# A change to a kernel

A Trainium2 kernel in raw Bass. Each change is traced through the code before it is run; then its result is given, and at the end why.

## The inputs

From the reference program:

~~~python
kernel_name = 'mk_xattn_ffn_d2_seqx_r4_9d0046'
~~~

The reference program's inputs, by name, type and shape:

~~~text
x: float32 [2, 512, 1024]
ctx_4096: float32 [2, 1024, 1024]
L0_xattn_wq: float32 [1024, 1024]
L0_xattn_wk: float32 [256, 1024]
L0_xattn_wv: float32 [256, 1024]
L0_xattn_wo: float32 [1024, 1024]
L0_xattn_ln_w: float32 [1024]
L0_ffn_W_base: float32 [1024, 1024]
L0_ffn_b_base: float32 [1024]
L0_ffn_W_router: float32 [8, 1024]
L0_ffn_A: float32 [8, 16, 1024]
L0_ffn_B: float32 [8, 1024, 16]
L1_xattn_Wq: float32 [1024, 4096]
L1_xattn_Wk: float32 [1024, 512]
L1_xattn_Wv: float32 [1024, 512]
L1_xattn_Wo: float32 [4096, 1024]
L1_ffn_A_w: float32 [512, 1024]
L1_ffn_B_w: float32 [1024, 512]
L1_ffn_Wq_w: float32 [16, 1024]
L1_ffn_keys: float32 [64, 16]
~~~

## The kernel

This version passes the check below. Parts that the changes do not touch are left out, as marked.

~~~python
from contextlib import ExitStack
import concourse.bass as bass
from concourse import mybir
F32 = mybir.dt.float32
F32R = mybir.dt.float32r
ALU = mybir.AluOpType
ACT = mybir.ActivationFunctionType
X = mybir.AxisListType.X
ds = bass.ds
P = 128
B, T, D = 2, 512, 1024
S = 1024
DC = D // P
TT = T // P
H0, KV0, HD0 = 32, 8, 32
R0 = H0 // KV0
H1, KV1, HD1 = 32, 4, 128
R1 = H1 // KV1
S1 = S + T
C0, C1 = S // P, S1 // P
# ... lines 21 to 27 left out
SCALE1 = 1.0 / float(HD1) ** 0.5
# ... lines 29 to 35 left out
G_KV0, G_Q0, G_WO0, G_K1, G_A0, G_BASE, G_B0, G_V1 = 0, 8, 16, 24, 32, 33, 41, 42
G_KV1, G_WO1, G_Z, G_BW = 50, 58, 90, 98
NG = 102
# ... lines 39 to 41 left out
UT = C0 // 2
GT = R0 * UT
# ... lines 44 to 46 left out
A_KV0, A_Q0, A_WO0, A_K1, A_BASE, A_V1, A_KV1, A_WO1, A_BW = 0, 8, 16, 24, 32, 40, 48, 56, 88
F_KV0, F_WO0, F_K1, F_BASE, F_V1, F_KV1, F_WO1, F_BW = 0, 1, 2, 3, 4, 5, 6, 10
V_KV0, V_Q0, V_K1, V_V1, V_KV1 = 0, 8, 16, 24, 32
NACC = 96
# ... lines 51 to 55 left out
STAGE = ([SLOT_C, SLOT_C + 1, SLOT_E, SLOT_E + 1]
         + [SLOT_S, SLOT_S + 1, SLOT_E, SLOT_E + 1, SLOT_V, SLOT_V + 1, SLOT_C, SLOT_C + 1] * 2
         + [SLOT_A + i for i in range(4)] + [SLOT_F + i for i in range(4)])
NST = len(STAGE)
ST_K0, ST_K1, ST_V1, ST_KV1 = 0, 4, 12, 20
PT1 = 3
NPT = 3
NUSED = 4
KVL = 8 * 16
# ... lines 65 to 68 left out
def block_program(nc, x_in, ctxT, w_kv0, w_kv1, wq0, wo0, lnw, wbase, bbase, a0, b0, wr0,
                  wq1, wo1, aw, bw, wr1, keysT, out):
    ctx = ExitStack()
    with ctx:
        def sb(name, shape, dt, stack=ctx):
            return stack.enter_context(nc.sbuf_tensor(name, shape, dt))
        def sem(name):
            return ctx.enter_context(nc.semaphore(name))
        k0s = nc.dram_tensor("k0s", [B, 2, KV0 * HD0, S], F32).ap()
        k1s = nc.dram_tensor("k1s", [B, 2, KV1, P, S1], F32).ap()
        sum0s = nc.dram_tensor("sum0s", [B, KV0, R0 * T], F32).ap()
        inv0s = nc.dram_tensor("inv0s", [B, KV0, R0 * T], F32).ap()
        v1s = nc.dram_tensor("v1s", [B, 2, C1, P, KV1 * HD1], F32).ap()
# ... lines 82 to 119 left out
        nmh, nml = ah[0:R0, 0, :], al[0:R0, 0, :]
# ... lines 121 to 127 left out
        with ExitStack() as part:
            v0h = sb("v0h", [P, C0, KV0 * HD0], F32R, part)
            v0l = sb("v0l", [P, C0, KV0 * HD0], F32R, part)
            with ExitStack() as inner:
                ch = sb("ch", [P, DC, S], F32R, inner)
                cl = sb("cl", [P, DC, S], F32R, inner)
                craw = sb("craw", [P, 2, S], F32, inner)
# ... lines 135 to 144 left out
        with ExitStack() as part:
            e1 = sb("e1", [P, 2 * TT, S1], F32, part)
            ph1 = sb("ph1", [P, PT1, T], F32R, part)
            pl1 = sb("pl1", [P, PT1, T], F32R, part)
            k1h = sb("k1h", [P, S1], F32R, part)
            k1l = sb("k1l", [P, S1], F32R, part)
            v1h = sb("v1h", [P, C1, P], F32R, part)
            v1l = sb("v1l", [P, C1, P], F32R, part)
            q1h = sb("q1h", [P, 2, T], F32R, part)
            q1l = sb("q1l", [P, 2, T], F32R, part)
# ... lines 155 to 167 left out
        ps = ctx.enter_context(nc.psum_tensor("ps", [P, 8, 512], F32))
        TB1 = (3, 4, 5)
        PVB, QB = 6, 7
# ... lines 171 to 182 left out
        ctx_landed = [sem(f"ctx_landed{i}") for i in range(2)]
        ctx_hi = sem("ctx_hi")
        ctx_lo = sem("ctx_lo")
        g_landed = [sem(f"g_landed{i}") for i in range(2)]
        g_hi = sem("g_hi")
        g_lo = sem("g_lo")
# ... lines 189 to 196 left out
        acc_evac = sem("acc_evac")
# ... lines 198 to 203 left out
        xt_lo = sem("xt_lo")
        qt_done = sem("qt_done")
        qt_hi = sem("qt_hi")
# ... lines 207 to 213 stand in the diff
        s0_ready = sem("s0_ready")
        mx0_done = sem("mx0_done")
        nm_turned = sem("nm_turned")
        nm_hi = sem("nm_hi")
# ... lines 218 to 230 left out
        s_ready = sem("s_ready")
# ... lines 232 to 239 left out
        p_used = sem("p_used")
# ... lines 241 to 253 left out
        def tile1(b, h, j, t):
            return b * NTILE + h * (R1 * TT) + (j * TT + t)
        def chunk1(b, h, j, c):
            return b * NCHUNK + h * (R1 * C1) + (j * C1 + c)
# ... lines 258 to 267 left out
        def item_bank(g, k):
            return SB0 + (g * NI0 + k) % 2
# ... lines 270 to 280 left out
        def early0(n):
            if n < 2 * GT:
                return [(0, n)]
            if n == 2 * GT + 1:
                return [(0, 2 * GT)]
            if n == 2 * GT + 3:
                return [(1, 0)]
            return [(1, n - 2 * GT - 4)] if n > 2 * GT + 4 else []
        def sum0_count(b, g, j):
            return b * (H0 * 8) + (g * R0 + j) // 2 * 16 + 32
        def head1(b, h, j):
# ... lines 292 to 297 stand in the diff
            else:
                eng.wait_ge(g_used, G(b, w_last) + w_extra)
        def stored(b, i):
            slot = STAGE[i]
            return st_done[slot], b * (STAGE.count(slot) * 32) + STAGE[:i + 1].count(slot) * 32
        def wait_slot(eng, b, i):
            if STAGE[i] in STAGE[:i]:
                semaphore, count = stored(b, i)
# ... lines 306 to 311 stand in the diff
                k = slot - SLOT_C
                return craw[:, k, 0:T].bitcast(F32R), craw[:, k, T:2 * T].bitcast(F32R)
            if slot < SLOT_V:
                k = 2 * (slot - SLOT_E)
                return stx[:, k, :], stx[:, k + 1, :]
            if slot < SLOT_A:
                k = 2 * (slot - SLOT_V)
                room = v0l[:, :, :].rearrange("p (s a) n -> p s (a n)", s=4)
# ... lines 320 to 326 stand in the diff
        def _(sp):
            def wait(semaphore, value):
                sp.wait_ge(semaphore, value)
                sp.sem_inc(sp_steps, 1)
            sp.dma_start(lnw_sb[:, :], lnw).then_inc(const_dma, 16)
            sp.dma_start(wr0_raw[:, :, :], wr0.rearrange("(c p) e -> p c e", p=P)).then_inc(const_dma, 16)
            sp.dma_start(wr1_raw[:, :, :], wr1.rearrange("(c p) e -> p c e", p=P)).then_inc(const_dma, 16)
            sp.dma_start(keys_sb[:, :], keysT).then_inc(const_dma, 16)
            sp.sem_inc(out_stored, 16)
# ... lines 336 to 343 stand in the diff
                    sp.dma_start(qraw[:, :, :], src).then_inc(q_landed, 16)
                def rows(w, c, lo=0, n=D):
                    return w[c * P:(c + 1) * P, lo:lo + n]
                def wq0_tile(g):
# ... lines 348 to 360 stand in the diff
                def store(i, acc, dst_h, dst_l):
                    wait(acc_evac, b * NACC + (acc + 2))
                    high, low = stage(i)
                    sp.dma_start(dst_h, high.bitcast(F32)).then_inc(st_done[STAGE[i]], 16)
                    sp.dma_start(dst_l, low.bitcast(F32)).then_inc(st_done[STAGE[i]], 16)
                def wait_stores(first, last):
                    for slot in sorted(set(STAGE[first:last])):
                        wait(*stored(b, max(i for i in range(first, last) if STAGE[i] == slot)))
                def k0_dst(part, i):
                    return k0s[ds(b, 1), part, (i // 2) * P:(i // 2 + 1) * P, (i % 2) * T:(i % 2 + 1) * T].rearrange("a p s -> p (a s)")
                def k1_dst(part, h, s0):
                    return k1s[ds(b, 1), part, h, :, s0:s0 + T].rearrange("a p s -> p (a s)")
# ... lines 373 to 380 left out
                def pack_k(g):
                    for r in range(3):
                        sp.dma_start(kp[r * HD0:(r + 1) * HD0, g % 3, :].bitcast(F32),
                                     k0s[ds(b, 1), r // 2, g * HD0:(g + 1) * HD0, :].rearrange("a p s -> p (a s)")).then_inc(k_packed[g % 2], 16)
# ... lines 385 to 388 left out
                def pack_max(g):
                    wait(mx0_done, item0(b, g, 2 * GT) + (4 if g + 1 < KV0 else 3))
                    for r, row in ((0, nmh), (1, nml)):
                        sp.dma_start(qp[NK0 + r:NK0 + r + 1, g % 2, :, :].bitcast(F32), row.bitcast(F32)).then_inc(m_packed[g % 2], 16)
                def store_sum(g, j):
                    wait(low0_out, head0(b, g, j) + 1)
                    sp.dma_start(sum0s[ds(b, 1), g, j * T:(j + 1) * T], low0[VW - 1:VW, j % 2, :]).then_inc(sum0_stored[j % 2], 16)
                def load_sums(g):
                    wait(sum0_stored[0], sum0_count(b, g, 2))
                    wait(sum0_stored[1], sum0_count(b, g, 3))
                    sp.dma_start(sum0[:, :], sum0s[ds(b, 1), g, :].rearrange("a (p n) -> (a p) n", p=P)).then_inc(sum0_landed, 16)
                def store_inverses(g):
                    wait(inv0_done, b * KV0 + g + 1)
                    sp.dma_start(inv0s[ds(b, 1), g, :].rearrange("a (p n) -> (a p) n", p=P), inv0[:, :]).then_inc(inv0_stored, 16)
                def load_inverses(g):
                    wait(inv0_stored, b * (KV0 * 16) + (g + 1) * 16)
                    if g > 0:
                        wait(act0_done, b * KV0 + g)
                    for j in range(R0):
                        sp.dma_start(rb0[j * HD0:(j + 1) * HD0, :],
                                     inv0s[ds(b, 1), g, j * T:(j + 1) * T].to_broadcast([HD0, T])).then_inc(rb0_landed, 16)
                wait_stores(ST_K0, ST_K1)
                wait(acc_evac, b * NACC + (A_KV0 + 9))
                pack_k(0)
                pack_k(1)
                wait(acc_evac, b * NACC + (A_Q0 + 2))
# ... lines 415 to 417 left out
                wait(acc_evac, b * NACC + (A_Q0 + 3))
# ... lines 419 to 425 left out
                wait(acc_evac, b * NACC + (A_Q0 + 9))
                def next_q(g, j):
                    if g + 2 < KV0:
                        wait(st_ready, tile0(b, g, j, UT - 1) + 1)
                        pack_q(g + 2, j)
                for g in range(KV0):
                    more, later = g + 1 < KV0, g + 2 < KV0
                    if g > 0:
                        next_q(g - 1, 3)
                    if later:
                        if g > 0:
                            wait(st_ready, tile0(b, g, 0, 0))
                        pack_k(g + 2)
                    if g > 0:
                        store_sum(g - 1, 2)
                    next_q(g, 0)
                    if g > 0:
# ... lines 443 to 455 stand in the diff
                    store_sum(g, 1)
                store_sum(KV0 - 1, 2)
                store_sum(KV0 - 1, 3)
                load_sums(KV0 - 1)
                store_inverses(KV0 - 1)
                load_inverses(KV0 - 1)
                wait(pv0_done, tile0(b, KV0 - 1, R0 - 1, UT - 1) + 1)
                load_ctx(1, 0)
                load_ctx(1, 1)
                sp.dma_start(bias_sb[:, :], bbase.rearrange("(a d) -> a d", a=1).to_broadcast([P, D])).then_inc(bias_landed, 16)
# ... lines 466 to 471 left out
                for c in range(1, DC):
                    load_g(G_K1 + c, rows(w_kv1, c, 0, 512), 512)
                load_g(G_A0, a0.rearrange("(c p) n -> p c n", p=P))
                load_g(G_BASE, rows(wbase, 0))
                for i in range(8):
                    store(ST_K1 + i, A_K1 + i, k1_dst(0, i // 2, (i % 2) * T), k1_dst(1, i // 2, (i % 2) * T))
                    if i == 3:
                        load_g(G_BASE + 1, rows(wbase, 1))
                for c in range(2, DC):
                    load_g(G_BASE + c, rows(wbase, c))
                load_g(G_B0, b0)
                for c in range(DC):
# ... lines 484 to 534 stand in the diff
            sp.wait_ge(out_stored, B * (TT * 16) + 16)
        @block.tensor
        def _(pe):
# ... lines 538 to 542 left out
            pe.sem_inc(p_used, NUSED)
            pe.sem_inc(qt_done, 1)
            pe.wait_ge(const_ready, 3)
            for b in range(B):
                def wait_acc(n):
                    pe.wait_ge(acc_evac, b * NACC + (n + 1))
                def gemm(w0, extra, acc, chunks, before=None):
                    n = len(chunks)
                    for c in range(n):
                        s = (w0 + c) % 2
                        for wait in chunks[c][0]:
                            wait()
                        pe.wait_ge(g_lo, G(b, w0 + c) + extra)
# ... lines 556 to 565 left out
                def evacuated(n, extra=0):
                    def wait(k):
                        pe.wait_ge(acc_evac, b * NACC + extra + (n + k + 2))
                    return wait
# ... lines 570 to 577 left out
                def ctx_chunk(pas, c):
                    return [lambda: pe.wait_ge(ctx_lo, b * (2 * DC) + (pas * DC + c + 1))]
# ... lines 580 to 590 left out
                def split_x(p):
                    def wait(c):
                        pe.wait_ge(xt_lo, b * (4 * DC) + (p * DC + c + 1))
                    return wait
# ... lines 595 to 606 left out
                def turn_max0(g):
                    pe.wait_ge(mx0_done, item0(b, g, 2 * GT) + 1)
# ... lines 609 to 611 left out
                    tr.then_inc(nm_turned, 1)
# ... lines 613 to 618 left out
                for g in range(KV0):
                    pe.wait_ge(g_lo, G(b, G_Q0 + g))
# ... lines 621 to 626 left out
                            mm.then_inc(g_used, 1)
                        if g >= 2:
                            stream0(early0((g - 2) * DC + c))
# ... lines 630 to 637 stand in the diff
                    if cs[-1] == DC - 1:
                        mm.then_inc(qt_done, 1)
                def transpose_p(bank, e, c, exps):
# ... lines 641 to 645 left out
                def broadcast_rinv(bank, src, ready, count, u):
# ... lines 647 to 650 left out
                def scores0(g, j, u):
# ... lines 652 to 654 left out
                    pe.wait_ge(exp0_done, n + GT + 1)
# ... lines 656 to 660 left out
                def pv0(g, j, u):
# ... lines 662 to 668 left out
                    else:
                        pe.wait_ge(exp0_done, tile0(b, g, j, u) + (GT + 3))
# ... lines 671 to 699 left out
                def split_act(i, extra=0):
                    return [lambda: pe.wait_ge(a_lo, b * NA + extra + (i + 1))]
# ... lines 702 to 718 left out
                pe.wait_ge(g_lo, G(b, G_A0))
# ... lines 720 to 747 left out
                def kv1_bank(c, s, k):
                    if k < 4:
                        w = slice(k * P, (k + 1) * P)
                        return [(ps[:, k, :], gh[:, s, w], gl[:, s, w], xh[:, c, :], xl[:, c, :], True, True)]
                    w = slice((k - 4) * P, (k - 3) * P)
# ... lines 753 to 760 stand in the diff
                        w = slice(t * P, (t + 1) * P)
                        for k in range(3):
                            m = slice(k * 512, (k + 1) * 512)
                            mm = mm3(ps[:, s_bank(j, t) + k, :], q1h[:, j % 2, w], q1l[:, j % 2, w], k1h[:, m], k1l[:, m], True, True)
# ... lines 765 to 803 stand in the diff
                                broadcast_rinv(QB, lambda i: rinv[:, j % 2, i, 0:1].to_broadcast([P, P]), rinv_done, unit1(b, h, j) + 1, unit1(b, h, j))
                    for step in pending:
                        pv1(*step)
                    def output1_read(k):
                        if k == PVB:
                            pe.wait_ge(act_done, unit1(b, h, R1 - 1) + 2)
                    gemm(G_WO1, h * DC, A_WO1, [(split_act(X_WO1 + c, h * R1), ring_bank) for c in range(R1)], output1_read)
                transpose_x(3)
                router(3)
                for c in range(DC):
                    s = (G_Z + c) % 2
                    pe.wait_ge(g_lo, G(b, G_Z + c))
# ... lines 816 to 834 left out
        def _(sc):
            def hi(o, i, scale=1.0):
                return sc.activation(o, i, ACT.Copy, scale=scale)
            sc.sem_inc(e_done, 2)
            sc.sem_inc(rb_done, 1)
            sc.sem_inc(exp0_done, GT + 2)
            sc.wait_ge(const_dma, 16 * 4)
            sc.wait_ge(dve_c, 3)
            hi(wrh[:, :, RC0:RC0 + E0], wr0_raw[:, :, :]).then_inc(const_hi, 1)
            hi(wrh[:, :, 0:RD1], wr1_raw[:, :, :]).then_inc(const_hi, 1)
            for b in range(B):
                def g_split(w, extra=0, slots=0):
                    sc.wait_ge(g_landed[w % 2], b * (NG * 8) + slots + (w // 2 + 1) * 16)
                    sc.wait_ge(g_used, G(b, w - 2) + extra)
                    n = cols_of(w)
                    hi(gh[:, w % 2, 0:n], graw[:, w % 2, 0:n]).then_inc(g_hi, 1)
                def q_split(u):
                    sc.wait_ge(q_landed, u * 16 + 16)
                    sc.wait_ge(qt_done, u + 1)
                    hi(qwh[:, :, :], qraw[:, :, :]).then_inc(q_hi, 1)
                def a_split(c, w, extra=0):
                    sc.wait_ge(g_used, G(b, w - 2) + extra)
                    hi(ah[:, c % 2, :], act[:, c, :]).then_inc(a_hi, 1)
                def evac(k, o, phase, w_last):
                    wait_bank(sc, b, phase, k, w_last)
                    hi(o, ps[:, k, :]).then_inc(ev_hi, 1)
                def xt_split(p):
                    for c in range(DC):
                        sc.wait_ge(xt_ready, b * (4 * DC) + (p * DC + c + 1))
                        hi(xh[:, c, :], ps[:, c, :], lnw_sb[:, c:c + 1] if p == 0 else 1.0).then_inc(xt_hi, 1)
                def ctx_split(pas, c):
                    sc.wait_ge(ctx_landed[c % 2], b * (2 * DC * 8) + (pas * DC // 2 + c // 2 + 1) * 16)
                    hi(ch[:, c, :], craw[:, c % 2, :]).then_inc(ctx_hi, 1)
                for c in range(DC):
                    g_split(G_KV0 + c)
                    ctx_split(0, c)
                g_split(G_Q0)
                for k in range(8):
# ... lines 873 to 889 stand in the diff
                def exp0(g, j, u):
                    n = tile0(b, g, j, u)
                    k = st_bank(u)
                    s = ps[:, k:k + 2, :].rearrange("p a n -> p (a n)")
                    sc.wait_ge(st_ready, n + 1)
                    if u < UT - 1:
# ... lines 896 to 899 left out
                        if m >= RP0:
                            last = m - RP0
                            sc.wait_ge(pv0_done, b * NT0 + (last // (UT - 1) * UT + last % (UT - 1) + 1))
                        sc.activation(ph0[:, m % RP0, :], s, ACT.Exp).then_inc(exp0_done, 1)
                    else:
                        if g * R0 + j >= 2:
                            sc.wait_ge(pv0_done, tile0(b, g, j, u) - 2 * UT + 1)
                        sc.activation(ex[:, j % 2, :], s, ACT.Exp).then_inc(exp0_done, 1)
                def low_out0(g, j):
                    sc.wait_ge(pv0_done, tile0(b, g, j, UT - 1) + 1)
                    sc.wait_ge(sum0_stored[j % 2], sum0_count(b, g, j) - 16)
                    sc.copy(low0[VR:VW, j % 2, :], ps[VR:VW, OB0[j % 2], :]).then_inc(low0_out, 1)
                def p_split(n, bank, o, slot, slots):
                    sc.wait_ge(t_ready, n + 1)
                    sc.wait_ge(p_used, n + (1 + NUSED - slots))
                    hi(o[:, slot, :], ps[:, bank, :]).then_inc(p_hi, 1)
                def copy_rb(u, o, bank):
                    sc.wait_ge(rb_ready, u + 1)
                    sc.wait_ge(act_done, u + 1)
# ... lines 919 to 931 stand in the diff
                low_out0(KV0 - 1, R0 - 1)
                for c in range(2, DC):
                    g_split(G_WO0 + c)
# ... lines 935 to 956 left out
                sc.wait_ge(*stored(b, ST_K1))
# ... lines 958 to 962 left out
                    wait_slot(sc, b, ST_V1 + k)
                    evac(k, stage(ST_V1 + k)[0], F_V1, G_V1 + 7)
                g_split(G_KV1 + 1)
# ... lines 966 to 971 stand in the diff
                for h in range(KV1):
                    def exp1(j, t):
                        sc.wait_ge(mx_done, tile1(b, h, j, t) + 1)
                        k = s_bank(j, t)
                        sc.activation(e1[:, (j % 2) * TT + t, :], ps[:, k:k + 3, :].rearrange("p a n -> p (a n)"),
# ... lines 977 to 998 stand in the diff
                            if j == R1 - 1 and t < 2:
                                g_split(G_WO1 + t, h * DC, h * (DC * 8))
                                sc.wait_ge(act_done, unit1(b, h, t) + 2)
                                a_split(t, G_WO1 + t, h * DC)
                    for c in range(2, R1):
                        g_split(G_WO1 + c, h * DC, h * (DC * 8))
                        sc.wait_ge(act_done, unit1(b, h, c) + 2)
                        a_split(c, G_WO1 + c, h * DC)
# ... lines 1007 to 1026 left out
        def _(po):
            po.sem_inc(g_lo, 2)
            po.sem_inc(q_lo, 1)
            po.sem_inc(lo0_pool, NACC)
# ... lines 1031 to 1035 left out
            for b in range(B):
                def lo(o, i, h):
                    return po.tensor_tensor(o, i, h.bitcast(F32), ALU.subtract)
                def g_split(w, extra=0):
                    po.wait_ge(g_hi, b * NG + extra + (w + 1))
                    n = cols_of(w)
                    s = w % 2
                    lo(gl[:, s, 0:n], graw[:, s, 0:n], gh[:, s, 0:n]).then_inc(g_lo, 1)
                def q_split(u):
                    po.wait_ge(q_hi, u + 1)
                    lo(qwl[:, :, :], qraw[:, :, :], qwh[:, :, :]).then_inc(q_lo, 1)
# ... lines 1047 to 1049 left out
                def ctx_split(pas, c):
                    po.wait_ge(ctx_hi, b * (2 * DC) + (pas * DC + c + 1))
                    lo(cl[:, c, :], craw[:, c % 2, :], ch[:, c, :]).then_inc(ctx_lo, 1)
# ... lines 1053 to 1057 left out
                def lay_values(g):
# ... lines 1059 to 1064 left out
                    po.tensor_tensor(vx[:, g % 2, :, 0:HD0], v0h[:, C0 - 2:C0, own].bitcast(F32), v0l[:, C0 - 2:C0, own].bitcast(F32), ALU.add).then_inc(vw_ready, 1)
# ... lines 1066 to 1069 left out
                po.wait_ge(g_lo, G(b, G_Q0 + 3))
# ... lines 1071 to 1082 left out
                def lo0(g, j, u):
                    n = split0(g, j, u)
                    po.wait_ge(exp0_done, tile0(b, g, j, u) + (GT + 3))
                    lo(pl0[:, n % RP0, :], e0[:, n % RE0, :], ph0[:, n % RP0, :]).then_inc(lo0_pool, 1)
# ... lines 1087 to 1089 left out
                for g in range(KV0):
                    for j in range(R0):
                        for u in range(UT - 1):
# ... lines 1093 to 1099 stand in the diff
                    g_split(G_WO0 + c)
                    ctx_split(1, c - 2)
                ctx_split(1, 6)
# ... lines 1103 to 1112 left out
                add.then_inc(bias_added, 1)
                for w in range(G_A0, G_KV1 + 8):
                    g_split(w)
# ... lines 1116 to 1123 stand in the diff
                g_split(G_Z + 1)
                inv_root(4)
                for w in range(G_Z + 2, NG):
                    g_split(w)
        @block.vector
        def _(v):
            v.sem_inc(p_lo, NPT)
            v.sem_inc(acc_evac, 1)
            v.sem_inc(act_done, 1)
            v.sem_inc(qt_lo, 1)
# ... lines 1134 to 1146 left out
            for b in range(B):
# ... lines 1148 to 1153 left out
                def lo(o, i, h):
# ... lines 1155 to 1191 left out
                def evac(k, i, o, h):
                    v.wait_ge(ev_hi, b * NEV + (i + 1))
                    lo(o, ps[:, k, :], h).then_inc(acc_evac, 1)
                def add_banks(phase, w_last, ph_extra=0, w_extra=0):
                    for k in range(8):
                        wait_bank(v, b, phase, k, w_last, ph_extra, w_extra)
                        xs = x[:, k // 2, (k % 2) * 512:(k % 2 + 1) * 512]
                        v.tensor_tensor(xs, ps[:, k, :], xs, ALU.add).then_inc(acc_evac, 1)
                def added(n):
                    v.wait_ge(acc_evac, b * NACC + (n + 1))
                def a_split(c, i, extra=0):
                    v.wait_ge(a_hi, b * NA + extra + (i + 1))
                    lo(al[:, c % 2, :], act[:, c, :], ah[:, c % 2, :]).then_inc(a_lo, 1)
# ... lines 1205 to 1213 left out
                def max0(g, k):
                    j, t, half = k // (2 * TT), k // 2 % TT, k % 2
                    v.wait_ge(s0_ready, b * (2 * NT0) + (g * 2 * GT + k + 1))
                    v.tensor_reduce(half0[:, t, j, half:half + 1], ps[:, item_bank(g, k), :], X, ALU.max).then_inc(mx0_done, 1)
                def join_max0(g):
                    v.wait_ge(mx0_done, item0(b, g, 2 * GT) + 2)
# ... lines 1220 to 1225 stand in the diff
                    for g, k in items:
                        if k < 2 * GT:
                            if k == 1 and g > 0:
                                split_max0(g - 1)
                            max0(g, k)
                        if k == 2 * GT - 1:
                            join_max0(g)
                        if k == 2 * GT and g == KV0 - 1:
                            split_max0(g)
                for g in range(KV0):
                    v.wait_ge(ev_hi, b * NEV + (V_Q0 + g + 1))
                    scaled_lo(ql[:, g, :], ps[:, g, :], SCALE0, qh[:, g, :]).then_inc(acc_evac, 1)
# ... lines 1238 to 1240 left out
                def q_evac(i, j, o, scale, h):
                    v.wait_ge(qt_hi, i + 1)
                    scaled_lo(o, ps[:, q_bank(j), :], scale, h).then_inc(qt_lo, 1)
                def p_split(n, bank, o, h, slot):
                    v.wait_ge(p_hi, n + 1)
                    lo(o[:, slot, :], ps[:, bank, :], h[:, slot, :]).then_inc(p_lo, 1)
# ... lines 1247 to 1249 left out
                def scale_out(u, o, rb, n):
                    v.wait_ge(p_used, n + (1 + NUSED))
                    v.wait_ge(rb_done, u + 2)
                    v.tensor_tensor(o, ps[:, PVB, :], rb, ALU.mult).then_inc(act_done, 1)
                def fold0(g, j):
                    v.wait_ge(low0_out, head0(b, g, j) + 1)
                    v.tensor_tensor(act[j * HD0:(j + 1) * HD0, g, :], ps[0:HD0, OB0[j % 2], :], low0[VR:VR + HD0, j % 2, :],
                                    ALU.add).then_inc(o0_free, 1)
                def invert0(g):
                    v.wait_ge(sum0_landed, b * (KV0 * 16) + (g + 1) * 16)
                    v.reciprocal(inv0[:, :], sum0[:, :]).then_inc(inv0_done, 1)
                for g in range(KV0):
                    for i in range(GT):
# ... lines 1263 to 1274 stand in the diff
                invert0(KV0 - 1)
                for c in range(2, DC):
                    a_split(c, X_WO0 + c)
# ... lines 1278 to 1319 left out
                for k in range(8):
                    evac(k, V_KV1 + k, *reversed(stage(ST_KV1 + k)))
                for h in range(KV1):
                    def max1(j, t):
# ... lines 1324 to 1333 stand in the diff
                            if j < R1 - 1:
                                max1(j + 1, t)
                            if t == 0:
                                invert(u, rinv[:, j % 2, :, 0], rs[:, j % 2, :, 0], tile1(b, h, j, TT - 1) + 3)
                            for i in range(3):
                                p_split(chunk1(b, h, j, 3 * t + i), TB1[i % NPT], pl1, ph1, i % PT1)
                                if t == 0 and i == 0 and j > 0:
# ... lines 1341 to 1347 stand in the diff
                        a_split(c, X_WO1 + c, h * R1)
                    add_banks(F_WO1, G_WO1 + 7, h * 7, h * DC)
                added(A_WO1 + 8 * KV1)
# ... lines 1351 to 1425 left out
~~~

## The check

Each version is built for the chip and then run in the instruction-level simulator with its race detector on. The run must end, and the outputs must be finite and agree with the reference within bounds. A version can fail by a data race, a semaphore race, a deadlock, NaN or inf, wrong values, a read of memory that it has not written, or a refusal by the build. The simulator fills memory that was never written with NaN and refuses most reads of bytes that still belong to an earlier tile.

## Change 1, to the kernel above

~~~diff
--- before.py
+++ after.py
@@ -207,7 +207,8 @@
         qt_lo = sem("qt_lo")
         q_packed = [[sem(f"q_packed{i}{j}") for j in range(R0)] for i in range(2)]
         k_packed = [sem(f"k_packed{i}") for i in range(2)]
-        kv_landed = sem("kv_landed")
+        k1_landed = sem("k1_landed")
+        v1_landed = sem("v1_landed")
         m_packed = [sem(f"m_packed{i}") for i in range(2)]
         vw_ready = sem("vw_ready")
         ones_laid = sem("ones_laid")
@@ -292,6 +293,8 @@
             return b * H1 + h * R1 + j
         ROUTER, ROUTED, LOW0, GATE0, ZB0, GATE1 = 0, 5, 6, 7, 1, (0, 5, 6, 7)
         NLN, NFP, NFA, NFD = 5, 6, 4, 11
+        def projects(h, j):
+            return h * R1 + j + 2 < H1 and not (h > 0 and j == 0)
         def wait_bank(eng, b, phase, k, w_last, ph_extra=0, w_extra=0):
             if k < 7:
                 eng.wait_ge(acc_done, b * NDONE + ph_extra + (phase * 7 + k + 1))
@@ -306,6 +309,8 @@
                 eng.wait_ge(semaphore, count - 32)
         def stage(i):
             slot = STAGE[i]
+            if i == ST_KV1:
+                return k1h[:, S:S1], k1l[:, S:S1]
             if slot < SLOT_C:
                 return sgh[:, slot - SLOT_S, :], sgl[:, slot - SLOT_S, :]
             if slot < SLOT_E:
@@ -320,7 +325,7 @@
                 return room[:, k, :], room[:, k + 1, :]
             if slot >= SLOT_F:
                 k = slot - SLOT_F
-                return e1[:, k, 0:T].bitcast(F32R), e1[:, k, T:2 * T].bitcast(F32R)
+                return e1[:, TT + k, 0:T].bitcast(F32R), e1[:, TT + k, T:2 * T].bitcast(F32R)
             k = 2 * (slot - SLOT_A)
             return act[:, k, :].bitcast(F32R), act[:, k + 1, :].bitcast(F32R)
         @block.sync
@@ -336,8 +341,8 @@
             for i in range(2):
                 sp.sem_inc(sum0_stored[i], 16)
             for b in range(B):
-                def load_g(w, src, cols=D, extra=0):
-                    wait(g_lo, b * NG + extra + (w + 1))
+                def load_g(w, src, cols=D, extra=0, of=b):
+                    wait(g_lo, of * NG + extra + (w + 1))
                     sp.dma_start(graw[:, w % 2, 0:cols], src).then_inc(g_landed[w % 2], 16)
                 def load_q(u, src):
                     wait(q_lo, u + 1)
@@ -348,13 +353,14 @@
                     return wq0.rearrange("(c p) n -> p c n", p=P)[:, :, ds(g * P, P)]
                 def wq1_tile(n):
                     return wq1.rearrange("(c p) n -> p c n", p=P)[:, :, ds(n * P, P)]
-                def load_ctx(pas, c):
+                def load_ctx(pas, c, of=b):
                     if c >= 2:
-                        wait(ctx_lo, b * (2 * DC) + (pas * DC + c - 1))
-                    sp.dma_start(craw[:, c % 2, :], ctxT[ds(b, 1), c * P:(c + 1) * P, :].rearrange("a p s -> p (a s)")).then_inc(ctx_landed[c % 2], 16)
+                        wait(ctx_lo, of * (2 * DC) + (pas * DC + c - 1))
+                    sp.dma_start(craw[:, c % 2, :], ctxT[ds(of, 1), c * P:(c + 1) * P, :].rearrange("a p s -> p (a s)")).then_inc(ctx_landed[c % 2], 16)
                 for c in range(DC):
-                    load_g(G_KV0 + c, rows(w_kv0, c, 0, 512), 512)
-                    load_ctx(0, c)
+                    if b == 0 or c >= 2:
+                        load_g(G_KV0 + c, rows(w_kv0, c, 0, 512), 512)
+                        load_ctx(0, c)
                     if c == 1:
                         wait(out_stored, b * (TT * 16) + 16)
                         sp.dma_start(x[:, :, :], x_in[ds(b, 1)].rearrange("a (t p) d -> p (a t) d", p=P)).then_inc(x_landed, 16)
@@ -443,13 +449,14 @@
                         store_sum(g - 1, 3)
                         load_sums(g - 1)
                     next_q(g, 1)
+                    store_sum(g, 0)
                     if g > 0:
                         store_inverses(g - 1)
-                        load_inverses(g - 1)
-                    store_sum(g, 0)
                     if more:
                         pack_max(g + 1)
-                    else:
+                    if g > 0:
+                        load_inverses(g - 1)
+                    if not more:
                         load_g(G_WO0 + 2, rows(wo0, 2))
                         load_g(G_WO0 + 3, rows(wo0, 3))
                     next_q(g, 2)
@@ -484,51 +491,61 @@
                     load_g(G_V1 + c, rows(w_kv1, c, 512, 512), 512)
                 def load_k1(h, lo, hi):
                     for part, dst in ((0, k1h), (1, k1l)):
-                        sp.dma_start(dst[:, lo:hi].bitcast(F32), k1s[ds(b, 1), part, ds(h, 1), :, lo:hi].rearrange("a h p s -> p (a h s)")).then_inc(kv_landed, 16)
+                        sp.dma_start(dst[:, lo:hi].bitcast(F32), k1s[ds(b, 1), part, ds(h, 1), :, lo:hi].rearrange("a h p s -> p (a h s)")).then_inc(k1_landed, 16)
                 def load_v1(h, lo, hi):
                     for part, dst in ((0, v1h), (1, v1l)):
-                        sp.dma_start(dst[:, lo:hi, :].bitcast(F32), v1s[ds(b, 1), part, lo:hi, :, ds(h * HD1, HD1)].rearrange("a c p n -> p (a c) n")).then_inc(kv_landed, 16)
+                        sp.dma_start(dst[:, lo:hi, :].bitcast(F32), v1s[ds(b, 1), part, lo:hi, :, ds(h * HD1, HD1)].rearrange("a c p n -> p (a c) n")).then_inc(v1_landed, 16)
+                load_q(head1(b, 0, 0), wq1_tile(0))
                 load_g(G_KV1, rows(w_kv1, 0))
                 load_g(G_KV1 + 1, rows(w_kv1, 1))
                 for i in range(8):
                     store(ST_V1 + i, A_V1 + i, v1_dst(0, i), v1_dst(1, i))
                 load_g(G_KV1 + 2, rows(w_kv1, 2))
                 load_g(G_KV1 + 3, rows(w_kv1, 3))
-                load_q(head1(b, 0, 0), wq1_tile(0))
                 wait_stores(ST_V1, ST_KV1)
                 load_k1(0, 0, S)
                 load_v1(0, 0, C0)
                 for c in range(4, DC):
                     load_g(G_KV1 + c, rows(w_kv1, c))
-                for i in range(8):
+                load_q(head1(b, 0, 1), wq1_tile(1))
+                for i in range(1, 8):
                     if i < 4:
                         store(ST_KV1 + i, A_KV1 + i, k1_dst(0, i, S), k1_dst(1, i, S))
                     else:
                         store(ST_KV1 + i, A_KV1 + i, v1_dst(0, C0 + i - 4), v1_dst(1, C0 + i - 4))
-                wait(*stored(b, ST_KV1))
-                load_k1(0, S, S1)
-                wait_stores(ST_KV1, NST)
+                wait_stores(ST_KV1 + 1, NST)
                 load_v1(0, C0, C1)
-                def head_weights(h, more):
-                    for j in range(1, R1):
+                def load_head(h, j):
+                    if h * R1 + j < H1:
                         load_q(head1(b, h, j), wq1_tile(h * R1 + j))
-                    for c in range(DC):
-                        if c == 4 and more:
-                            load_q(head1(b, h + 1, 0), wq1_tile((h + 1) * R1))
-                            wait(s_ready, tile1(b, h + 1, 0, 0))
-                            load_k1(h + 1, 0, S)
-                            load_k1(h + 1, S, S1)
-                            wait(p_used, chunk1(b, h + 1, 0, 0) + NUSED)
-                            load_v1(h + 1, 0, C0)
-                            load_v1(h + 1, C0, C1)
-                        load_g(G_WO1 + c, wo1[ds(h * (R1 * HD1) + c * P, P), :], extra=h * DC)
-                for h in range(KV1 - 1):
-                    head_weights(h, True)
-                head_weights(KV1 - 1, False)
+                def load_wo1(h, c):
+                    load_g(G_WO1 + c, wo1[ds(h * (R1 * HD1) + c * P, P), :], extra=h * DC)
+                for h in range(KV1):
+                    load_wo1(h, 0)
+                    load_wo1(h, 1)
+                    for j in range(2, R1 + 2):
+                        load_head(h, j)
+                    if h + 1 < KV1:
+                        wait(s_ready, tile1(b, h + 1, 0, 0))
+                        load_k1(h + 1, 0, S)
+                        load_k1(h + 1, S, S1)
+                    for c in range(2, 4):
+                        load_wo1(h, c)
+                    if h + 1 < KV1:
+                        wait(p_used, chunk1(b, h + 1, 0, 0) + NUSED)
+                        load_v1(h + 1, 0, C0)
+                        load_v1(h + 1, C0, C1)
+                    for c in range(4, DC):
+                        load_wo1(h, c)
                 for c in range(DC):
                     load_g(G_Z + c, rows(aw, c, 0, N1), N1)
                 for c in range(ZB):
                     load_g(G_BW + c, rows(bw, c))
+                if b + 1 < B:
+                    wait(p_used, chunk1(b, KV1 - 1, R1 - 1, C1 - 1) + (1 + NUSED))
+                    for c in range(2):
+                        load_g(G_KV0 + c, rows(w_kv0, c, 0, 512), 512, 0, b + 1)
+                        load_ctx(0, c, b + 1)
                 for t in range(TT):
                     wait(acc_evac, b * NACC + (A_BW + 2 * t + 3))
                     sp.dma_start(out[ds(b, 1), t * P:(t + 1) * P].rearrange("a p d -> p (a d)"), x[:, t, :]).then_inc(out_stored, 16)
@@ -630,8 +647,9 @@
                 def q_project(h, j, cs):
                     if cs[0] == 0:
                         pe.wait_ge(q_lo, head1(b, h, j) + 2)
-                        pe.wait_ge(qt_lo, head1(b, h, j) + 1)
-                        if j >= 3:
+                        if h > 0 or j > 1:
+                            pe.wait_ge(qt_lo, head1(b, h, j) + 1)
+                        if h > 0 or j >= 3:
                             pe.wait_ge(rb_done, unit1(b, h, j) - 1)
                     for c in cs:
                         mm = mm3(ps[:, q_bank(j), :], qwh[:, c, :], qwl[:, c, :], xh[:, c, :], xl[:, c, :], c == 0, c == DC - 1)
@@ -753,8 +771,14 @@
                     return [(ps[:, k, :], xh[:, c, w], xl[:, c, w], gh[:, s, 512:], gl[:, s, 512:], True, True)]
                 gemm(G_KV1, 0, A_KV1, [([], kv1_bank)] * DC, split_x(2))
                 for h in range(KV1):
+                    def emptied1(k):
+                        pe.wait_ge(acc_evac, b * NACC + (h - 1) * 8 + (A_WO1 + k + 2))
                     def scores1(j, t):
                         a = tile1(b, h, j, t)
+                        if j == 0 and t < 2:
+                            emptied1(3 * t + 2)
+                        if j == 0 and t == 0:
+                            pe.wait_ge(k1_landed, b * (14 * 16) + (2 + 4 * h) * 16)
                         pe.wait_ge(e_done, a + (2 if j > 0 else 1))
                         if t == 0:
                             pe.wait_ge(qt_lo, head1(b, h, j) + 2)
@@ -765,39 +789,49 @@
                         mm.then_inc(s_ready, 1)
                     def pv1(j, c):
                         if c == 0:
+                            if j == 0:
+                                pe.wait_ge(v1_landed, (b * KV1 + h + 1) * 64)
+                                emptied1(PVB)
                             pe.wait_ge(act_done, unit1(b, h, j) + 1)
                         pe.wait_ge(p_lo, chunk1(b, h, j, c) + (1 + NPT))
                         mm3(ps[:, PVB, :], v1h[:, c, :], v1l[:, c, :], ph1[:, c % PT1, :], pl1[:, c % PT1, :],
                             c == 0, c == C1 - 1).then_inc(p_used, 1)
-                    pe.wait_ge(acc_evac, b * NACC + h * 8 + (A_WO1 - 3))
-                    q_project(h, 0, list(range(DC)))
-                    pe.wait_ge(kv_landed, b * (KV1 * KVL) + h * KVL + KVL)
-                    pe.wait_ge(acc_evac, b * NACC + h * 8 + (A_WO1 + 1))
-                    scores1(0, 0)
-                    scores1(0, 1)
-                    q_project(h, 1, [0, 1])
-                    scores1(0, 2)
-                    q_project(h, 1, [2, 3])
-                    scores1(0, 3)
-                    q_project(h, 1, [4, 5, 6, 7])
+                    if h == 0:
+                        emptied1(TB1[0])
+                        q_project(h, 0, list(range(DC)))
+                        scores1(0, 0)
+                        emptied1(QB)
+                        q_project(h, 1, [0, 1])
+                        scores1(0, 1)
+                        q_project(h, 1, [2, 3])
+                        scores1(0, 2)
+                        q_project(h, 1, [4, 5, 6, 7])
+                        scores1(0, 3)
+                    else:
+                        scores1(0, 0)
+                        scores1(0, 1)
+                        emptied1(QB)
+                        q_project(h, 2, [0, 1, 2, 3])
+                        scores1(0, 2)
+                        q_project(h, 2, [4, 5, 6, 7])
+                        scores1(0, 3)
                     q_steps = [{3: [0, 1], 4: [2], 5: [3], 6: [4, 5], 7: [6], 8: [7]}, {c: [c - 1] for c in range(1, DC + 1)}]
                     pending = []
                     for j in range(R1):
                         for t in range(TT):
-                            ahead = 2 if j == 0 and t == 0 else 0
                             for i in range(3):
-                                if i == ahead and j < R1 - 1:
+                                if i == 0 and j < R1 - 1:
                                     scores1(j + 1, t)
                                 c = 3 * t + i
                                 pe.wait_ge(p_lo, chunk1(b, h, j, c) + 1)
                                 transpose_p(TB1[c % NPT], e1[:, (j % 2) * TT:(j % 2) * TT + TT, :], c, tile1(b, h, j, TT - 1) + 3)
-                                if c in q_steps[j > 0] and j < R1 - 2:
+                                if c in q_steps[j > 0] and projects(h, j):
                                     q_project(h, j + 2, q_steps[j > 0][c])
                                 pending.append((j, c))
                                 while len(pending) > LAG1 or pending[0][0] < j:
                                     pv1(*pending.pop(0))
                             if t == 3:
-                                if j < R1 - 2:
+                                if h * R1 + j + 2 < H1:
                                     pe.wait_ge(qt_lo, head1(b, h, j) + 4)
                                 else:
                                     pe.wait_ge(rb_done, unit1(b, h, j) + 1)
@@ -873,17 +907,12 @@
                     evac(k, stage(ST_K0 + k)[0] if k < 4 else v0h[:, 2 * k - 8:2 * k - 6, :].rearrange("p a n -> p (a n)"), F_KV0, G_KV0 + 7)
                 g_split(G_Q0 + 1)
                 xt_split(0)
-                def split_max0(g):
-                    sc.wait_ge(nm_turned, b * KV0 + g + 1)
-                    hi(nmh, ps[0:R0, item_bank(g, 2 * GT), :]).then_inc(nm_hi, 1)
                 for i in range(ST_K0, ST_K1):
                     sc.wait_ge(*stored(b, i))
                 for g in range(KV0):
                     sc.wait_ge(g_used, G(b, G_Q0 + g))
                     hi(qh[:, g, :], ps[:, g, :], SCALE0).then_inc(ev_hi, 1)
                     g_split(G_Q0 + g + 2)
-                    if g == 5:
-                        split_max0(0)
                 def q_evac(h, j, o, scale):
                     sc.wait_ge(qt_done, head1(b, h, j) + 2)
                     hi(o, ps[:, q_bank(j), :], scale).then_inc(qt_hi, 1)
@@ -919,13 +948,10 @@
                     sc.copy(o, ps[:, bank, :]).then_inc(rb_done, 1)
                 for g in range(KV0):
                     for i in range(GT):
-                        if i == 10 and g + 1 < KV0:
-                            split_max0(g + 1)
                         exp0(g, i // UT, i % UT)
-                        if i == UT - 1 and g > 0:
-                            low_out0(g - 1, R0 - 1)
-                        elif i % UT == UT - 1 and i > UT:
-                            low_out0(g, i // UT - 1)
+                        if i % UT == 0 and g * R0 + i // UT >= 2:
+                            low_out0(*divmod(g * R0 + i // UT - 2, R0))
+                low_out0(KV0 - 1, R0 - 2)
                 for t in range(2):
                     sc.wait_ge(act0_done, b * KV0 + t + 1)
                     a_split(t, G_WO0 + t)
@@ -966,6 +992,7 @@
                 xt_split(2)
                 for c in range(2, DC):
                     g_split(G_KV1 + c)
+                q_split(head1(b, 0, 0))
                 for k in range(8):
                     wait_slot(sc, b, ST_KV1 + k)
                     evac(k, stage(ST_KV1 + k)[0], F_KV1, G_KV1 + 7)
@@ -977,22 +1004,29 @@
                                       ACT.Exp, bias=nmax[:, j % 2, t:t + 1], accum_out=rs[:, j % 2, t, 0:1]).then_inc(e_done, 1)
                     def p_split1(j, c):
                         p_split(chunk1(b, h, j, c), TB1[c % NPT], ph1, c % PT1, PT1)
-                    q_split(head1(b, h, 0))
-                    q_evac(h, 0, q1h[:, 0, :], SCALE1)
-                    q_split(head1(b, h, 1))
-                    for t in range(TT):
-                        exp1(0, t)
-                    q_evac(h, 1, q1h[:, 1, :], SCALE1)
-                    q_split(head1(b, h, 2))
+                    if h == 0:
+                        q_evac(h, 0, q1h[:, 0, :], SCALE1)
+                        q_split(head1(b, h, 1))
+                        for t in range(3):
+                            exp1(0, t)
+                        q_evac(h, 1, q1h[:, 1, :], SCALE1)
+                        exp1(0, 3)
+                        q_split(head1(b, h, 2))
+                    else:
+                        for t in range(TT):
+                            exp1(0, t)
+                        q_evac(h, 2, q1h[:, 0, :], SCALE1)
                     for j in range(R1):
                         for t in range(TT):
                             for i in range(3):
                                 if i == 2 and j < R1 - 1:
+                                    if h == 0 and j == 0 and t == 0:
+                                        sc.wait_ge(v1_landed, b * (KV1 * 64) + 64)
                                     exp1(j + 1, t)
                                 p_split1(j, 3 * t + i)
-                                if t == 3 and i == 0 and j < R1 - 3:
+                                if t == 3 and i == 0 and h * R1 + j + 3 < H1:
                                     q_split(head1(b, h, j + 3))
-                            if t == 2 and j < R1 - 2:
+                            if t == 2 and projects(h, j):
                                 q_evac(h, j + 2, q1h[:, j % 2, :], SCALE1)
                             if t == TT - 1:
                                 copy_rb(unit1(b, h, j), rb1[:, :], QB)
@@ -1093,7 +1127,7 @@
                             lo0(g, j, u)
                             if j == 1 and u == 0 and 0 < g < KV0 - 1:
                                 lay_values(g + 1)
-                            if j == 2 and u == 2 and g > 0:
+                            if j == 3 and u == 2 and g > 0:
                                 scale0(g - 1)
                 scale0(KV0 - 1)
                 for c in range(2, DC):
@@ -1116,8 +1150,9 @@
                     if w == G_V1 + 3:
                         inv_root(3)
                 for h in range(KV1):
-                    for j in range(R1):
-                        q_split(head1(b, h, j))
+                    for j in range(0 if h == 0 else 3, R1 + 3):
+                        if h * R1 + j < H1:
+                            q_split(head1(b, h, j))
                     for c in range(R1):
                         g_split(G_WO1 + c, h * DC)
                 g_split(G_Z)
@@ -1220,6 +1255,8 @@
                     v.sem_inc(dve_steps, 1)
                     v.tensor_reduce(nm0[:, :, :], half0[:, :, :, :], X, ALU.max, negate=True).then_inc(nm_found, 1)
                 def split_max0(g):
+                    v.wait_ge(nm_turned, b * KV0 + g + 1)
+                    v.tensor_copy(nmh, ps[0:R0, item_bank(g, 2 * GT), :]).then_inc(nm_hi, 1)
                     v.wait_ge(nm_hi, b * KV0 + g + 1)
                     lo(nml, ps[0:R0, item_bank(g, 2 * GT), :], nmh).then_inc(mx0_done, 1)
                 def stream0(items):
@@ -1263,12 +1300,11 @@
                         if g + 1 < KV0:
                             for items in ahead0(g, i):
                                 stream0(items)
-                        if i == UT - 1 and g > 0:
-                            fold0(g - 1, R0 - 1)
-                        elif i % UT == UT - 1 and i > UT:
-                            fold0(g, i // UT - 1)
-                        if i == 8 and g > 0:
+                        if i % UT == 1 and g * R0 + i // UT >= 2:
+                            fold0(*divmod(g * R0 + i // UT - 2, R0))
+                        if i == 10 and g > 0:
                             invert0(g - 1)
+                fold0(KV0 - 1, R0 - 2)
                 for t in range(2):
                     a_split(t, X_WO0 + t)
                 fold0(KV0 - 1, R0 - 1)
@@ -1324,10 +1360,16 @@
                         v.wait_ge(s_ready, tile1(b, h, j, t) + 1)
                         v.tensor_reduce(nmax[:, j % 2, t:t + 1], ps[:, s_bank(j, t):s_bank(j, t) + 3, :].rearrange("p a n -> p (a n)"), X, ALU.max,
                                         negate=True).then_inc(mx_done, 1)
-                    q_evac(head1(b, h, 0), 0, q1l[:, 0, :], SCALE1, q1h[:, 0, :])
-                    for t in range(TT):
-                        max1(0, t)
-                    q_evac(head1(b, h, 1), 1, q1l[:, 1, :], SCALE1, q1h[:, 1, :])
+                    if h == 0:
+                        q_evac(head1(b, h, 0), 0, q1l[:, 0, :], SCALE1, q1h[:, 0, :])
+                        for t in range(3):
+                            max1(0, t)
+                        q_evac(head1(b, h, 1), 1, q1l[:, 1, :], SCALE1, q1h[:, 1, :])
+                        max1(0, 3)
+                    else:
+                        for t in range(TT):
+                            max1(0, t)
+                        q_evac(head1(b, h, 2), 2, q1l[:, 0, :], SCALE1, q1h[:, 0, :])
                     for j in range(R1):
                         u = unit1(b, h, j)
                         for t in range(TT):
@@ -1341,7 +1383,7 @@
                                     scale_out(u - 1, act[:, j - 1, :], rb1[:, :], chunk1(b, h, j - 1, C1 - 1))
                             if j == R1 - 1 and t < 2:
                                 a_split(t, X_WO1 + t, h * R1)
-                            if t == 2 and j < R1 - 2:
+                            if t == 2 and projects(h, j):
                                 q_evac(head1(b, h, j) + 2, j + 2, q1l[:, j % 2, :], SCALE1, q1h[:, j % 2, :])
                     scale_out(unit1(b, h, R1 - 1), act[:, R1 - 1, :], rb1[:, :], chunk1(b, h, R1 - 1, C1 - 1))
                     for c in range(2, R1):
~~~

### Trace

1. Hunks in the diff's order.
 - `kv_landed` becomes `k1_landed` and `v1_landed`.
 - `projects(h, j)` is added.
 - `stage(ST_KV1)` becomes `k1h/k1l[:, S:S1]`. The SLOT_F stages move to `e1[:, TT + k]`.
 - `load_g` and `load_ctx` gain `of`, and batch 1's first two chunks are loaded at the end of batch 0.
 - `store_sum(g, 0)`, `pack_max` and `load_inverses` are reordered.
 - The head-0 K/V loads and the per-head q, K, V and wo1 loads on SP are reordered.
 - PE: `q_project` waits, `emptied1`, the first scores, and the steps of `q_project`.
 - ScalarE: `split_max0` leaves for VectorE, `low_out0` moves, `q_split`/`q_evac` are re-timed.
 - Pool: `scale0` moves to j == 3, and the order of `q_split` against `g_split` changes.
 - VectorE: `nmh` copy, `fold0`, `invert0`, `max1`, `q_evac`.

2. Constants: H1 = 32 and KV1 = 4, so R1 = 8. TT = 4, C1 = 12, DC = 8. `head1(b,h,j) = b*32 + h*8 + j`.

3. Do the split landing semaphores count right? K: head 0 issues `load_k1(0, 0, S)`, 2 DMAs; heads 1 to 3 issue 4 each, 14 in all per batch. The wait `b*(14*16) + (2+4*h)*16` gives 32, 96, 160 and 224 in batch 0. V: 4 DMAs per head, 64, and the wait is `(b*KV1+h+1)*64`. Each wait needs every increment issued so far, so both close.

4. Who writes `k1h[:, S:S1]` for head 0? ScalarE writes it by `evac(0, stage(ST_KV1)[0], ...)`, VectorE the low part. `scores1(0,0)` calls `emptied1(2)`, with h = 0: `acc_evac >= b*96 - 8 + 56 + 4 = 52`, i.e. A_KV1 + 4, so bank 0's evacuation has finished. Before that, the gemm needed G_KV1 + 4 to + 7, loaded after `wait_stores(ST_V1, ST_KV1)`. Closed.

5. Does an exponent overwrite a SLOT_F stage not yet stored? `exp1(0, t)` writes `e1[:, 0..3]`; the stages sit in `e1[:, 4..7]`. The first write there, `exp1(1, 0)`, is behind `sc.wait_ge(v1_landed, b*(KV1*64)+64)`, whose last two DMAs follow `wait_stores(ST_KV1 + 1, NST)`. Closed by that line.

6. Bank reuse at h = 0: `emptied1(3)` gives A_KV1 + 5 = 53, which equals the old `A_WO1 - 3`. `emptied1(QB)` gives 57, which equals the old `A_WO1 + 1`. They agree. The definitions of `q_bank` and `s_bank` are left out.

7. SP's per-head order, batch 0, h = 0. `load_wo1(0, 0)` and `load_wo1(0, 1)` come first. The wait in `load_g` is `g_lo >= w + 1`: 59 and 60. Pool starts with `po.sem_inc(g_lo, 2)`, and after weights 0 to 57 (G_KV1 + 7) g_lo is 60. Both pass. Then `for j in range(2, R1 + 2): load_head(h, j)` loads units 2 to 9. Units 0 and 1 were loaded earlier, so q_landed ends at 10 * 16 = 160. Unit 9's load waits `q_lo >= 10`, which is 1 + units 0 to 8 split; ScalarE splits unit 8 at j = 5, so this proceeds.

8. Next on SP: `wait(s_ready, tile1(0,1,0,0))`, all 32 tiles of head 0. The last is `scores1(7, 3)`, issued in PE's j = 6. It can be reached. Then `load_k1(1, ...)`, and then `load_wo1(0, 2)`: w = 60, `g_lo >= 61`. The count is 60 after weight 57, so 61 needs Pool's split of G_WO1 + 0.

9. When does Pool split G_WO1 + 0? The new loop: `for j in range(0 if h == 0 else 3, R1 + 3): if h * R1 + j < H1: q_split(head1(b, h, j))`, then `g_split(G_WO1 + c, h * DC)`. For h = 0 the range is 0 to 10, and 10 < 32, so Pool does units 0 to 10 before any wo1 split. The Trainium skill's PSUM page calls the GpSimd queue strict FIFO; the `g_split` cannot pass the blocked `q_split`. Pool's unit 10 waits `q_hi >= 11`.

10. Who raises q_hi to 11? ScalarE's `q_split(head1(b, h, j + 3))` under `t == 3 and i == 0 and h * R1 + j + 3 < H1`. At h = 0, j = 7 it is unit 10, waiting `q_landed >= 10*16 + 16 = 176`. Step 7 left q_landed at 160.

11. Who loads unit 10? `load_head(h, j)` with h*8 + j = 10: h = 0 stops at j = 9, so it is h = 1, j = 2. SP reaches it only after `load_wo1(0, 2)` to `load_wo1(0, 7)` and `load_wo1(1, 0)`, `(1, 1)`. Could a left-out line load it? Per batch the printed loads are units 0, 1 and 2 to 31, 32 in all, and q_landed's count by unit leaves no room for another.

12. The cycle: SP at `load_wo1(0, 2)` waits for g_lo 61; that needs Pool past `q_split(10)`; that needs ScalarE's `q_split(10)`; that needs q_landed 176; that needs SP past `load_wo1(0, 2)`. No printed increment breaks it.

13. Would the cycle vanish if Pool split earlier? Later on SP stands `wait(p_used, chunk1(b, 1, 0, 0) + NUSED)`, 96 + 4, all 96 chunks of head 0. ScalarE's `p_split1(7, 10)` and `(7, 11)` stand behind the blocked `q_split(10)`, so p_used stops short. A second cycle through the same missing load.

14. Remaining places. `split_max0` on VectorE: `tensor_copy` from PSUM into the SBUF row `nmh`, guarded by `nm_turned` and followed by a wait on `nm_hi`; legal for the engine. `low_out0`: trips 2 to 31 emit heads 0 to 29, then 30 and 31, so each is emitted once; `fold0` follows the same divmod. The batch-1 prefetch waits for the last p_used, but it stands after the cycle in time. No earlier certain fault shows in these lines.

15. Forecast. The accounting of the new semaphores and the staging moves close by their waits. The q prefetch distance does not: consumers want unit 10 within head 0, and SP loads it only in head 1 behind work that depends on those consumers. This holds on every schedule, so the run is expected to stop in the second attention of batch 0, in a deadlock.

Verdict before the run: it deadlocks (chance of passing: 3 in 100).

### Result

The version deadlocked.

~~~text
DeadlockException: Deadlock detected!
simulate(): machine quiescent with 31 timeline(s) still parked — deadlock:
  core 0 I-24618: parked on SemWait { wait: SyncWait { sync_type: semaphore, id: 116, ant_name: Some("q_landed"), wait_mode: sem_ge_imm, wait_value: Some(176), wait_reg: None }, receive_overhead_ns: 4 }
  core 0 I-29538: parked on SemWait { wait: SyncWait { sync_type: semaphore, id: 117, ant_name: Some("q_hi"), wait_mode: sem_ge_imm, wait_value: Some(11), wait_reg: None }, receive_overhead_ns: 35 }
  core 0 I-31558: parked on SemWait { wait: SyncWait { sync_type: semaphore, id: 190, ant_name: Some("p_hi"), wait_mode: sem_ge_imm, wait_value: Some(95), wait_reg: None }, receive_overhead_ns: 7 }
[cut]
~~~

## Trying a fix

Step 12's cycle: `q_landed` 176 is ScalarE's wait for unit 10, `q_hi` 11 is Pool's, and `p_hi` 95 is VectorE's for chunk 94, as in step 13. SP's range must end one unit later per head, to match both consumers.

~~~diff
--- before.py
+++ after.py
@@ -524,5 +524,5 @@
                     load_wo1(h, 0)
                     load_wo1(h, 1)
-                    for j in range(2, R1 + 2):
+                    for j in range(2 if h == 0 else 3, R1 + 3):
                         load_head(h, j)
                     if h + 1 < KV1:
~~~

SP now loads units 2 to 10, then 11 to 18, 19 to 26 and 27 to 31, each once. Unit 10 waits for `q_lo` 11, which unit 9's split gives in j = 6, before `load_wo1(0, 2)`. Pool then reaches its wo1 splits. The count per batch stays 32. The main risk is a race or a wrong count in the moved waits or left-out buffers, which the deadlock would have hidden; the traced counts weigh for passing. Chance of passing: 80 in 100.

The patched version passed the check.

The pass confirms that unit 10's load was the missing step, and no fault hidden behind the deadlock showed; the patched version was not run on a chip. The patch cures the fault and keeps the change's prefetch distance. It gives up a little freedom: the next head's `load_k1` now also stands behind `load_head(h, R1 + 2)` and its `q_lo` wait. The other hunks passed only together, so none is proven alone.

## Why change 1 failed

On queues that run in order, the loader must issue, before its next blocking wait, each tile that its consumers take ahead of the work which frees that wait. Before the change, Pool took only the current head's q tiles ahead of its wo1 splits, and SP loaded those same tiles before that head's wo1 weights. By the code, a chip would hang too (not run): the waits are circular in program order, whatever the timing.

The trace in hindsight. The forecast was right. Steps 9 to 12 decided it, and the recounted numbers hold. Step 13's forecast that `p_split1(7, 10)` would be held back agrees with the message. Its second cycle used the same missing load, and the patched version removes it with that load. Step 6 left `q_bank` and `s_bank` open because their lines are left out; the first run stopped too early to settle them, and the patched version passes with those lines unchanged.

To carry over. When a prefetch distance is changed in consumers on several in-order queues, list for each loop trip the tiles that every consumer takes and the tiles that the loader issues before its next blocking wait. A single tile missing at the boundary can close a cycle.
